# Graph aggregation with residual, then a top-two mixture-of-experts feed-forward

A Trainium2 kernel in raw Bass, and a series of changes to it. Each change is traced through the code, then its result is given.

The kernel writes one instruction queue per engine by hand and orders them only through semaphores. The first phase walks `NT` row tiles in groups of four: VectorE and ScalarE build a scaled incidence tile from `adj`, TensorE transposes and multiplies it, Pool adds the residual, and the rows are normalised, stored in `xtab` and scored by the router, while the expert weights are scaled and split into FP16 high and low parts. After a routing step on VectorE, the second phase loops over expert tiles of 256 slots with two-slot buffers indexed by `u = s % 2`. Pool gathers rows of `xtab` into `x_g`, TensorE, ScalarE and VectorE compute the two products, and Pool scatters `y` into `out` with an adding DMA. Most semaphores in the two loops count events per tile or per weight, so a wait names the count that the awaited one produces.

## The inputs

The reference program's inputs, by name, type and shape:

~~~text
x: float32 [4096, 256]
adj: float32 [4096, 4096]
L0_ffn_router_w: float32 [256, 8]
L0_ffn_router_b: float32 [8]
L0_ffn_w1: float32 [8, 256, 1024]
L0_ffn_b1: float32 [8, 1024]
L0_ffn_w2: float32 [8, 1024, 256]
L0_ffn_b2: float32 [8, 256]
~~~

## The kernel

This version passes the check below. Parts that the changes do not touch are left out, as marked.

~~~python
from contextlib import ExitStack
import concourse.bass as bass
from concourse import mybir
ALU = mybir.AluOpType
ACT = mybir.ActivationFunctionType
AX_X = mybir.AxisListType.X
F32 = mybir.dt.float32
F32R = mybir.dt.float32r
F16 = mybir.dt.float16
BF16 = mybir.dt.bfloat16
I32 = mybir.dt.int32
U32 = mybir.dt.uint32
RADD = bass.bass_isa.ReduceOp.add
P = 128
LN_EPS = 1e-5
HEAD_EPS = 1e-12
PAD_ROWS = 2 * P
TINY = 1e-30
W_TOP = 2.0 ** 14
H_TOP = 2.0 ** 15
X_SCALE = 256.0
def is_static(v):
    return isinstance(v, int)
def wait(eng, semaphore, value):
    if is_static(value) and value <= 0:
        return
    eng.wait_ge(semaphore, value)
def gnn_moe_kernel(nc, x, adj, router_w, router_b, w1, b1, w2, b2, out):
    N, D = x.shape
    E, _, F = w1.shape
    DC = D // P
    JC = N // P
    NT = N // P
    RING = 4
    GROUPS = 4
    GJ = JC // GROUPS
    GW = GJ * P
    XCH = 4
    XROW = 2 * D + 2 * E
    ctx = ExitStack()
    with ctx:
        def sb(name, shape, dt, stack=ctx):
            return stack.enter_context(nc.sbuf_tensor(name, shape, dt))
        def ps(name, shape, dt, stack=ctx):
            return stack.enter_context(nc.psum_tensor(name, shape, dt))
        def sem(name):
            return ctx.enter_context(nc.semaphore(name))
        W = F * D // P
        WH = W // 2
        FC = F // P
        TT = 2 * P
        EXPERT_TILES = 2 * N // TT + E - 1
        HALVES = 2 * EXPERT_TILES
        PADS = N + PAD_ROWS
        w_hl = nc.dram_tensor("split_weights", [E, 2, P, 2, W], F16, kind="Internal").ap()
        xtab = nc.dram_tensor("expert_inputs", [N, XROW // 2], U32, kind="Internal").ap()
# ... lines 57 to 112 left out
        w_junk = sb("w_junk", [P, WH], BF16, st2)
        w_sq = sb("w_sq", [P, 2], F32, st2)
        w_sum = sb("w_sum", [P, 1], F32, st2)
        w_tot = sb("w_tot", [P, 1], F32, st2)
        w_root = sb("w_root", [P, 1], F32, st2)
        w_cut = sb("w_cut", [P, 1], F32, st2)
        w_scale = sb("w_scale", [P, 1], F32, st2)
        tr_ps = ps("tr_ps", [P, 2, GW], F32, st2)
        acc_ps = ps("acc_ps", [P, 2, 2 * D], F32, st2)
        ep_ps = ps("ep_ps", [P, 512], F32, st2)
        lg_ps = ps("lg_ps", [P, 512], F32, st2)
        x_loaded = [sem(f"x_loaded{c}") for c in range(4)]
        adj_loaded = [sem(f"adj_loaded{a}") for a in range(RING)]
        res_loaded = [sem("res_loaded0"), sem("res_loaded1")]
        consts_loaded = sem("consts_loaded")
        ident_set = sem("ident_set")
        eps_set = sem("eps_set")
        constants_set = sem("constants_set")
        pool_waited = sem("pool_waited")
        ln_moments, ln_sdev, ln_scale, ln_scale_r, ln_chain = (
            sem("ln_moments"), sem("ln_sdev"), sem("ln_scale"), sem("ln_scale_r"), sem("ln_chain"))
        cur_f_ready, cur_hi_ready, cur_ready = sem("cur_f_ready"), sem("cur_hi_ready"), sem("cur_ready")
        mask_ready, count_ready, inc_ready = sem("mask_ready"), sem("count_ready"), sem("inc_ready")
        cnt_ready, root_ready, rclip_ready, rinv_ready = sem("cnt_ready"), sem("root_ready"), sem("rclip_ready"), sem("rinv_ready")
        transposed, hi_ready, lo_ready, multiplied = sem("transposed"), sem("hi_ready"), sem("lo_ready"), sem("multiplied")
        deg_ready, rdeg_ready, part_ready, part_x_ready = sem("deg_ready"), sem("rdeg_ready"), sem("part_ready"), sem("part_x_ready")
        x2_ready, x2_stats, x2_moments, sd_ready, rstd_ready, nmr_ready = (
            sem("x2_ready"), sem("x2_stats"), sem("x2_moments"), sem("sd_ready"), sem("rstd_ready"), sem("nmr_ready"))
        xn_ready, xhi_ready, xlo_ready, xnT_psum, xnT_ready = (
            sem("xn_ready"), sem("xhi_ready"), sem("xlo_ready"), sem("xnT_psum"), sem("xnT_ready"))
        logits_psum, logits_ready, top_ready, idx_ready = sem("logits_psum"), sem("logits_ready"), sem("top_ready"), sem("idx_ready")
        x2_stored = [sem("x2_stored0"), sem("x2_stored1")]
        xhl_stored = [sem("xhl_stored0"), sem("xhl_stored1")]
        w_loaded = [sem("w1_loaded"), sem("w2_loaded")]
        w_squared, w_summed, w_total, w_rooted, w_norm_ready, w_cut_ready, w_scale_ready = (
            sem("w_squared"), sem("w_summed"), sem("w_total"), sem("w_rooted"), sem("w_norm_ready"), sem("w_cut_ready"),
            sem("w_scale_ready"))
        w_scaled, w_hi_ready, w_parted, w_stored = sem("w_scaled"), sem("w_hi_ready"), sem("w_parted"), sem("w_stored")
        rows_stored = sem("rows_stored")
        st2.close()
# ... lines 153 to 161 left out
        SLOTS = 2 * NT
# ... lines 163 to 235 left out
        w_resident = sem("w_resident_experts")
        idx_copied = sem("idx_copied")
        gathered = [sem("gathered0"), sem("gathered1")]
        x_turned, x_t_ready, gate_copied = sem("x_turned"), sem("x_t_ready"), sem("gate_copied")
        product1, relu_ready, h_hi_ready, h_lo_ready = sem("product1"), sem("relu_ready"), sem("h_hi_ready"), sem("h_lo_ready")
        product2, y1_ready, y_ready = sem("product2"), sem("y1_ready"), sem("y_ready")
        s_idx_copied, scattered = sem("s_idx_copied"), sem("scattered")
        def spread(ap, shape):
            return ap.broadcast_to(shape)
        def experts_looped(eng, step):
            for s in range(3):
                step(s, s % 2)
            with eng.Fori(0, (EXPERT_TILES - 3) // 2) as i:
                step(i * 2 + 3, 1)
                step(i * 2 + 4, 0)
        def resident_weights(sp):
            sp.wait_ge(logits_ready, NT)
            sp.wait_ge(rows_stored, 1)
            sp.dma_start(b1_rows[:], b1.rearrange("e (c p) -> (e c) p", p=P)).then_inc(b1_loaded, 16)
            sp.dma_start(w_res[:, 0, :, :, :].rearrange("p m h w -> p m (h w)"), w_hl[0].rearrange("m p h w -> p m (h w)")
                         ).then_inc(w_arrived[0], 16)
            sp.wait_ge(zeroed, 1)
            sp.dma_start(out[N:PADS, :].rearrange("(h p) d -> p h d", p=P), zero_rows[:]).then_inc(pads_cleared, 16)
            sp.dma_start(b2_all[:].rearrange("p e d -> p (e d)"),
                         b2.rearrange("(o e) d -> o (e d)", o=1).broadcast_to([P, E * D])).then_inc(b2_loaded, 16)
            sp.wait_ge(comb_ready, 1)
            sp.dma_start(xtab[:, D:D + E].rearrange("(t p) e -> p t e", p=P), comb[:].bitcast(U32)
                         ).then_inc(comb_stored, 16)
            for e in range(1, E):
                sp.dma_start(w_res[:, e, :, :, :].rearrange("p m h w -> p m (h w)"), w_hl[e].rearrange("m p h w -> p m (h w)")
                             ).then_inc(w_arrived[e % 2], 16)
                sp.wait_ge(w_arrived[(e - 1) % 2], 16 * ((e - 1) // 2 + 1))
                sp.sem_inc(w_resident, 1)
            sp.wait_ge(w_arrived[(E - 1) % 2], 16 * ((E - 1) // 2 + 1))
            sp.sem_inc(w_resident, 1)
            sp.wait_ge(comb_stored, 16)
            sp.wait_ge(pads_cleared, 16)
        def dve_routing(dve):
            steps = [0]
            def link(ins):
                steps[0] += 1
                ins.then_inc(route, 1)
                dve.wait_ge(route, steps[0])
            TE = [P, NT, E]
            V = nc.vector
            dve.wait_ge(rows_stored, 1)
            dve.wait_ge(logits_ready, NT)
            dve.wait_ge(constants_set, 11)
            V.memset(zero_rows[:], 0.0).then_inc(zeroed, 1)
            for k in range(2):
                src = logits if k == 0 else rest
                link(V.tensor_reduce(best[:, k, :], src[:], AX_X, ALU.max))
                link(V.tensor_tensor(equal[:], src[:], spread(best[:, k, :].rearrange("p (t o) -> p t o", o=1), TE), ALU.is_equal))
                link(V.tensor_tensor(ranked[:], equal[:], spread(order_e[:].rearrange("p (o e) -> p o e", o=1), TE), ALU.mult))
                link(V.tensor_reduce(first[:], ranked[:], AX_X, ALU.max))
                link(V.tensor_tensor(chosen[:, k, :, :], ranked[:], spread(first[:].rearrange("p (t o) -> p t o", o=1), TE), ALU.is_equal))
                if k == 0:
                    link(V.scalar_tensor_tensor(rest[:], chosen[:, 0, :, :], -3.0e38, logits[:], ALU.mult, ALU.add))
            V.tensor_tensor(either[:], chosen[:, 0, :, :], chosen[:, 1, :, :], ALU.add).then_inc(chosen_ready, 1)
            V.tensor_tensor(gap[:], best[:, 1, :], best[:, 0, :], ALU.subtract).then_inc(gap_ready, 1)
            dve.wait_ge(ranks_ready, 1)
            link(V.tensor_copy(totals[:], total_ps[:, 0:NT * E].rearrange("p (t e) -> p e t", e=E)))
            flat = lambda a: a[:].rearrange("p e t -> p (e t)")
            link(V.tensor_tensor_scan(flat(running), ones_row[:, 0:NT * E], flat(totals), 0.0, ALU.mult, ALU.add))
            link(V.tensor_tensor(before[:], running[:], totals[:], ALU.subtract))
# ... lines 301 to 357 left out
            link(V.tensor_tensor(scatter_idx[:], idx_f[:], spread(pad_rows[:].rearrange("p (o h) -> p o h", o=1), [P, EXPERT_TILES, 2]), ALU.min))
            dve.sem_inc(routed, 1)
        def pe_routing(pe):
            pe.wait_ge(b1_loaded, 16)
# ... lines 362 to 375 left out
        def act_routing(act):
            act.wait_ge(gap_ready, 1)
            nc.scalar.activation(gap_exp[:], gap[:], ACT.Exp).then_inc(gap_exp_ready, 1)
            for q in range(4):
                act.wait_ge(half_ready, q + 1)
                j = slice(q * SLOTS // 4, (q + 1) * SLOTS // 4)
                nc.scalar.activation(half_val[:, j, 1, :], half_hot[:, q % 2, :, :], ACT.Copy, scale=lane_col[:, 0:1]
                                     ).then_inc(half_lo_ready, 1)
            act.wait_ge(b1_summed, 1)
            nc.scalar.activation(b_norm[:], bn_ps[:, 0:E], ACT.Sqrt).then_inc(b1_rooted, 1)
        def tile_e(eng, s):
            return eng.value_load(tile_expert[0:1, bass.ds(s, 1)], min_val=0, max_val=E - 1)
        def pe_experts(pe):
            pe.wait_ge(routed, 1)
            def turn(s, u):
                wait(pe, gathered[u], (s // 2 + 1) * 32 if is_static(s) else (s - u) * 16 + 32)
                wait(pe, x_t_ready, s)
                for hl in range(2):
                    for c in range(DC):
                        for half in range(2):
                            m = nc.tensor.transpose(xt_ps[:, hl, c, half * P:(half + 1) * P],
                                                    x_g[:, u, half, :].bitcast(F16)[:, hl * D + c * P:hl * D + (c + 1) * P], ident16[:])
                m.then_inc(x_turned, 1)
            def first_product(s, u):
                e = tile_e(pe, s)
                pe.wait_ge(w_resident, e + 1)
                pe.wait_ge(x_t_ready, s + 1)
                for f in range(FC):
                    if f % 2 == 0:
                        wait(pe, relu_ready, (s - 1) * FC + f + 2)
                    o = h_ps[:, f, :]
                    n = 0
# ... lines 408 to 415 left out
            def second_product(s, u):
                e = tile_e(pe, s)
                pe.wait_ge(h_lo_ready, s * 2 + 2)
                wait(pe, y1_ready, s - 1)
                for half in range(2):
                    n = 0
# ... lines 422 to 428 left out
            def step(s, u):
                turn(s, u)
                if not is_static(s) or s >= 2:
                    second_product(s - 2, u)
                first_product(s, u)
# ... lines 434 to 436 left out
        def act_experts(act):
            act_routing(act)
            act.wait_ge(routed, 1)
            def step(s, u):
                e = tile_e(act, s)
                for f in range(FC):
                    if f % 2 == 0:
                        act.wait_ge(product1, s * (FC // 2) + f // 2 + 1)
                    if f % (FC // 2) == 0:
                        wait(act, h_lo_ready, (s - 1) * 2 + f // (FC // 2) + 1)
                    nc.scalar.activation(h_f[:, f, :], h_ps[:, f, :], ACT.Relu, bias=b1s[:, bass.ds(e, 1), f],
                                         scale=ch[:, bass.ds(e, 1)]).then_inc(relu_ready, 1)
                    if f % (FC // 2) == FC // 2 - 1:
                        act.wait_ge(relu_ready, s * FC + f + 1)
                        if f < FC // 2:
                            wait(act, product2, s - 1)
                        fs = slice(f + 1 - FC // 2, f + 1)
                        nc.scalar.activation(h_hl[:, u, 0, fs, :], h_f[:, fs, :], ACT.Copy).then_inc(h_hi_ready, 1)
            experts_looped(act, step)
        def dve_experts(dve):
            dve.wait_ge(routed, 1)
            dve.wait_ge(b2_loaded, 16)
            def combine(s, u):
                e = tile_e(dve, s)
                dve.wait_ge(product2, s + 1)
                wait(dve, y_ready, s)
                nc.vector.scalar_tensor_tensor(y1[:], y_ps[:, u, :, :], c2[:, bass.ds(e, 1)],
                                               spread(b2_all[:, bass.ds(e, 1), :], [P, 2, D]), ALU.mult, ALU.add
                                               ).then_inc(y1_ready, 1)
                dve.wait_ge(y1_ready, s + 1)
                wait(dve, scattered, (s - 1) * 32)
                for half in range(2):
                    m = nc.vector.tensor_scalar(y[:, u, half, :], y1[:, half, :], tile_gate[:, u, half:half + 1], None, ALU.mult)
                m.then_inc(y_ready, 1)
            def step(s, u):
                dve.wait_ge(x_turned, s + 1)
                flat4 = lambda a: a.rearrange("p h c t -> p (h c t)")
                nc.vector.tensor_copy(flat4(x_t[:]), flat4(xt_ps[:])).then_inc(x_t_ready, 1)
                if not is_static(s) or s >= 2:
                    combine(s - 2, u)
                e = tile_e(dve, s)
                wait(dve, y_ready, s - 1)
                nc.vector.tensor_copy(tile_gate[:, u, :].rearrange("p (h o) -> p h o", o=1),
                                      x_g[:, u, :, :].bitcast(F32)[:, :, bass.ds(e + D, 1)]).then_inc(gate_copied, 1)
                for h in range(2):
                    dve.wait_ge(h_hi_ready, s * 2 + h + 1)
                    fs = slice(h * FC // 2, (h + 1) * FC // 2)
                    nc.vector.tensor_tensor(h_hl[:, u, 1, fs, :], h_f[:, fs, :], h_hl[:, u, 0, fs, :], ALU.subtract
                                            ).then_inc(h_lo_ready, 1)
            experts_looped(dve, step)
            combine(EXPERT_TILES - 2, (EXPERT_TILES - 2) % 2)
            combine(EXPERT_TILES - 1, (EXPERT_TILES - 1) % 2)
        def pool_experts(pool):
            pool.wait_ge(routed, 1)
            pool.wait_ge(comb_stored, 16)
            pool.wait_ge(pads_cleared, 16)
            def gather(s, u):
                wait_apart(pool, gate_copied, s - 1)
                wait_apart(pool, x_turned, s - 1)
                nc.gpsimd.tensor_copy(g_idx[:, u, :], gather_idx[:, bass.ds(s, 1), :].rearrange("p o h -> p (o h)")
                                      ).then_inc(idx_copied, 1)
                wait_apart(pool, idx_copied, s + 1)
                for half in range(2):
                    nc.gpsimd.indirect_dma_start(x_g[:, u, half, :], None, xtab[:, :],
                                                 bass.IndirectOffsetOnAxis(ap=g_idx[:, u, half:half + 1], axis=0)
                                                 ).then_inc(gathered[u], 16)
            def scatter(s, u):
                wait_apart(pool, scattered, s * 32)
                nc.gpsimd.tensor_copy(s_idx[:, u, :], scatter_idx[:, bass.ds(s, 1), :].rearrange("p o h -> p (o h)")
                                      ).then_inc(s_idx_copied, 1)
                wait_apart(pool, s_idx_copied, s + 1)
                wait_apart(pool, y_ready, s + 1)
                for half in range(2):
                    nc.gpsimd.indirect_dma_start(out[:, :], bass.IndirectOffsetOnAxis(ap=s_idx[:, u, half:half + 1], axis=0),
                                                 y[:, u, half, :], None, compute_op=ALU.add).then_inc(scattered, 16)
            def step(s, u):
                gather(s, u)
                if not is_static(s) or s >= 3:
                    scatter(s - 3, (u + 1) % 2)
            experts_looped(pool, step)
            for s in range(EXPERT_TILES - 3, EXPERT_TILES):
                scatter(s, s % 2)
            pool.wait_ge(scattered, EXPERT_TILES * 32)
        block = ctx.enter_context(nc.Block())
        def tiles_looped(eng, step, first, last):
            for i in range(first):
                for u in range(4):
                    step(4 * i + u, u, i)
            with eng.Fori(first, NT // 4 - last) as i:
                for u in range(4):
                    step(i * 4 + u, u, i)
            for i in range(NT // 4 - last, NT // 4):
                for u in range(4):
                    step(4 * i + u, u, i)
        @block.sync
        def _(sp):
            def load_x(c):
                if c >= 4:
                    sp.wait_ge(cur_f_ready, XCH * (c - 3))
                sp.dma_start(x_in[:, c % 4, :, :], x[c * XCH * P:(c + 1) * XCH * P, :].rearrange("(t p) d -> p t d", p=P)
                             ).then_inc(x_loaded[c % 4], 16)
            def load_adj(t, u):
                wait(sp, transposed, GROUPS * (t - RING) + GROUPS)
                sp.dma_start(adj_t[:, u, :], adj[bass.ds(t * P, P), :]).then_inc(adj_loaded[u], 16)
            def load_res(t, u):
                wait(sp, part_x_ready, t - 1)
                sp.dma_start(x_res[:, u % 2, :], x[bass.ds(t * P, P), :]).then_inc(res_loaded[u % 2], 16)
            def load_weights(e, which):
                n = e * 2 + which
                if is_static(n) and n == 0:
                    sp.wait_ge(cur_ready, NT // XCH)
                wait(sp, w_parted, (n - 2) * 2 + 2)
                src = (w1[bass.ds(e, 1), :, :].rearrange("o (c p) f -> p (o c) f", p=P) if which == 0 else
                       w2[bass.ds(e, 1), :, :].rearrange("o (c p) d -> p (o c) d", p=P))
                sp.dma_start(w_in[:, which, :].rearrange("p (c f) -> p c f", c=DC if which == 0 else FC), src
                             ).then_inc(w_loaded[which], 16)
            def store_weights(e, which):
                sp.wait_ge(w_parted, (e * 2 + which) * 2 + 2)
                sp.dma_start(w_hl[bass.ds(e, 1), which, :, :, :].rearrange("o p h w -> p (o h) w"), w_parts[:]
                             ).then_inc(w_stored, 16)
            def step(t, u, i):
                if not is_static(t) or t + 3 < NT:
                    load_adj(t + 3, (u + 3) % 4)
                load_res(t, u)
                if u == 0:
                    load_weights(i, 0)
                    if not is_static(i) or i >= 1:
                        store_weights(i - 1, 0)
                if u == 2:
                    load_weights(i, 1)
                    if not is_static(i) or i >= 1:
                        store_weights(i - 1, 1)
            for c in range(4):
                load_x(c)
            load_adj(0, 0)
            for c in range(4, NT // XCH):
                load_x(c)
            load_adj(1, 1)
            load_adj(2, 2)
            tiles_looped(sp, step, 1, 1)
            store_weights(E - 1, 0)
            store_weights(E - 1, 1)
            sp.wait_ge(w_stored, 16 * 2 * E)
            resident_weights(sp)
        def wait_apart(pool, semaphore, value):
            if is_static(value) and value <= 0:
                return
            pool.wait_ge(semaphore, value)
            pool.sem_inc(pool_waited, 1)
        @block.gpsimd
        def _(pool):
            nc.gpsimd.memset(ident[:], 0.0).then_inc(ident_set, 1)
            pool.wait_ge(ident_set, 1)
            nc.gpsimd.affine_select(out=ident[:], in_=ident[:], compare_op=ALU.not_equal, fill=1.0, base=0,
                                    pattern=[[-1, P]], channel_multiplier=1).then_inc(ident_set, 1)
            def numbers(a, pattern, base, across):
                nc.gpsimd.iota(a, pattern, base=base, channel_multiplier=across, allow_small_or_imprecise_dtypes=True
                               ).then_inc(constants_set, 1)
            pool.wait_ge(ident_set, 2)
            nc.gpsimd.tensor_copy(ident16[:], ident[:]).then_inc(constants_set, 1)
            numbers(lanes[:], [[1, P]], 0, 0)
            numbers(lanes_b[:], [[1, P]], 0, 0)
            numbers(lane_col[:], [[0, 1]], 0, 1)
            numbers(order_e[:], [[-1, E]], E, 0)
            numbers(tok_hi[:], [[0, 2], [-1, NT]], 2 * N // P, 0)
            numbers(pad_rows[:], [[P, 2]], N, 1)
            nc.gpsimd.memset(ones_b[:], 1.0).then_inc(constants_set, 1)
            nc.gpsimd.memset(ones_f[:], 1.0).then_inc(constants_set, 1)
            nc.gpsimd.memset(ones_row[:], 1.0).then_inc(constants_set, 1)
            pool.wait_ge(constants_set, 10)
            nc.gpsimd.affine_select(out=earlier[:], in_=ones_b[:], compare_op=ALU.is_gt, fill=0.0, base=0,
                                    pattern=[[1, P]], channel_multiplier=-1).then_inc(constants_set, 1)
            for c in range(NT // XCH):
                pool.wait_ge(cur_hi_ready, c + 1)
                nc.gpsimd.tensor_tensor(cur[:, c * XCH:(c + 1) * XCH, 1, :], cur_f[:, c % 2, :, :],
                                        cur32[:, c * XCH:(c + 1) * XCH, 0, :], ALU.subtract).then_inc(cur_ready, 1)
            def sum_squares(e, which):
                n = e * 2 + which
                pool.wait_ge(w_squared, n * 2 + 2)
                nc.gpsimd.tensor_tensor(w_sum[:], w_sq[:, 0:1], w_sq[:, 1:2], ALU.add).then_inc(w_summed, 1)
                wait_apart(pool, w_summed, n + 1)
                nc.gpsimd.partition_all_reduce(w_tot[:], w_sum[:], P, RADD).then_inc(w_total, 1)
            def split_weights(e, which):
                n = e * 2 + which
                wait(pool, w_stored, n * 16)
                for h in range(2):
                    cols = slice(h * WH, (h + 1) * WH)
                    wait_apart(pool, w_scaled, n * 2 + h + 1)
                    nc.gpsimd.tensor_copy(w_parts[:, 0, cols], w_in[:, which, cols]).then_inc(w_hi_ready, 1)
                    pool.wait_ge(w_hi_ready, n * 2 + h + 1)
                    nc.gpsimd.tensor_tensor(w_parts[:, 1, cols], w_in[:, which, cols], w_parts[:, 0, cols], ALU.subtract
                                            ).then_inc(w_parted, 1)
            def epilogue(t, u):
                pool.wait_ge(part_ready, t + 1)
                wait(pool, res_loaded[u % 2], (t // 2 + 1) * 16 if is_static(t) else ((t - u % 2) * 8 + 16))
                nc.gpsimd.tensor_tensor(part[:, u % 2, :], part[:, u % 2, :], x_res[:, u % 2, :], ALU.add
                                        ).then_inc(part_x_ready, 1)
            def low(t, u):
                pool.wait_ge(xhi_ready, t + 1)
                nc.gpsimd.tensor_tensor(xhl[:, u % 2, 1, :], xn[:, u % 2, :], xhl[:, u % 2, 0, :], ALU.subtract
                                        ).then_inc(xlo_ready, 1)
            def step(t, u, i):
                epilogue(t, u)
                if not is_static(t) or t >= 1:
                    low(t - 1, u - 1)
                if u == 2:
                    split_weights(i, 0)
                if u == 0 and (not is_static(i) or i >= 1):
                    split_weights(i - 1, 1)
                if u == 1:
                    sum_squares(i, 0)
                if u == 3:
                    sum_squares(i, 1)
            tiles_looped(pool, step, 1, 1)
            split_weights(E - 1, 1)
            low(NT - 1, 3)
            pool_experts(pool)
        @block.scalar
        def _(act):
# ... lines 656 to 658 left out
            def ln_root(c):
                act.wait_ge(ln_moments, XCH * (c + 1))
                nc.scalar.activation(sdev[:, c % 2, :], mom[:, c % 2, :, 1], ACT.Sqrt, bias=eps_c[:, 0:1]
                                     ).then_inc(ln_sdev, 1)
# ... lines 663 to 677 left out
            def count(t, u, g):
                act.wait_ge(mask_ready, t * GROUPS + g + 1)
                m = mask[:, u % 2, g * GW:(g + 1) * GW]
                nc.scalar.activation(m, m, ACT.Copy, accum_out=cnt4[:, u % 2, g:g + 1]).then_inc(count_ready, 1)
            def sqrt_count(t, u):
                act.wait_ge(cnt_ready, t + 1)
                nc.scalar.activation(root[:, u % 2:u % 2 + 1], cnt[:, u % 2:u % 2 + 1], ACT.Sqrt).then_inc(root_ready, 1)
            def split_hi(t, u, g):
                act.wait_ge(transposed, t * GROUPS + g + 1)
                wait(act, multiplied, t * GROUPS + g - 1)
                nc.scalar.activation(inc_hi[:, g % 2, :], tr_ps[:, g % 2, :], ACT.Copy).then_inc(hi_ready, 1)
            def add_half(t, u):
                b = u % 2
                act.wait_ge(multiplied, (t + 1) * GROUPS)
                act.wait_ge(rdeg_ready, t + 1)
                nc.scalar.activation(part[:, b, :], acc_ps[:, b, D:2 * D], ACT.Copy, scale=rdeg[:, b:b + 1]
                                     ).then_inc(part_ready, 1)
            def root_variance(t, u):
                act.wait_ge(x2_moments, t + 1)
                nc.scalar.activation(sd_b[:], mom_b[:, 1:2], ACT.Sqrt, bias=eps_c[:, 0:1]).then_inc(sd_ready, 1)
            def normalise(t, u):
                b = u % 2
                act.wait_ge(nmr_ready, t + 1)
                wait(act, xlo_ready, t - 1)
                nc.scalar.activation(xn[:, b, :], x2[:, b, :], ACT.Identity, bias=nmr_b[:, 0:1], scale=rstd_b[:, 0:1]
                                     ).then_inc(xn_ready, 1)
                act.wait_ge(xn_ready, t + 1)
                if not is_static(t) or t >= 2:
                    wait(act, xhl_stored[b], (t - b) * 8)
                nc.scalar.activation(xhl[:, b, 0, :], xn[:, b, :], ACT.Copy).then_inc(xhi_ready, 1)
            def copy_transposed(t):
                act.wait_ge(xnT_psum, t + 1)
                nc.scalar.activation(xnT[:].rearrange("p c t -> p (c t)"), ep_ps[:, 0:D], ACT.Copy
                                     ).then_inc(xnT_ready, 1)
            def store(t, u):
                b = u % 2
                act.wait_ge(x2_ready, t + 1)
                act.dma_start(out[bass.ds(t * P, P), :], x2[:, b, :]).then_inc(x2_stored[b], 16)
            def store_input(t, u):
                b = u % 2
                act.wait_ge(xlo_ready, t + 1)
                act.dma_start(xtab[bass.ds(t * P, P), 0:D], xhl[:, b, :, :].rearrange("p h d -> p (h d)").bitcast(U32)
                              ).then_inc(xhl_stored[b], 16)
            def square_weights(e, which, h):
                n = e * 2 + which
                if h == 0:
                    act.wait_ge(w_loaded[which], e * 16 + 16)
                    wait(act, w_total, n)
                wait(act, w_squared, n * 2 + h)
                nc.scalar.activation(w_junk[:], w_in[:, which, h * WH:(h + 1) * WH], ACT.Square,
                                     accum_out=w_sq[:, h:h + 1]).then_inc(w_squared, 1)
            def root_weights(e, which):
                act.wait_ge(w_total, e * 2 + which + 1)
                nc.scalar.activation(w_root[:], w_tot[:], ACT.Sqrt).then_inc(w_rooted, 1)
            def scale_weights(e, which, h):
                if h == 0:
                    act.wait_ge(w_scale_ready, e * 2 + which + 1)
                cols = w_in[:, which, h * WH:(h + 1) * WH]
                nc.scalar.activation(cols, cols, ACT.Copy, scale=w_scale[:, 0:1]).then_inc(w_scaled, 1)
            def weights(u, i, g):
                if u % 2 == 1 and g % 2 == 1:
                    square_weights(i, u // 2, g // 2)
                if u % 2 == 0 and (u == 2 or not is_static(i) or i >= 1):
                    e = i if u == 2 else i - 1
                    if g == 0:
                        root_weights(e, (u // 2 + 1) % 2)
                    if g % 2 == 1:
                        scale_weights(e, (u // 2 + 1) % 2, g // 2)
# ... lines 746 to 750 left out
            def step(t, u, i):
                behind = lambda k: not is_static(t) or t >= k
                ahead = lambda k: not is_static(t) or t + k < NT
                for g in range(GROUPS):
                    split_hi(t, u, g)
                    if g == 0 and behind(1):
                        add_half(t - 1, u - 1)
                    if g == 0 and ahead(1):
                        count(t + 1, u + 1, GROUPS - 1)
                    if g >= 1 and ahead(2):
                        count(t + 2, u, g - 1)
                    if g == 0 and behind(2):
                        normalise(t - 2, u - 2)
                    if g == 2 and ahead(1):
                        sqrt_count(t + 1, u + 1)
                    if g == 2 and behind(1):
                        store(t - 1, u - 1)
                    if g == 2 and behind(2):
                        copy_transposed(t - 2)
                        store_input(t - 2, u - 2)
                    if g == 3 and behind(1):
                        root_variance(t - 1, u - 1)
                    weights(u, i, g)
# ... lines 774 to 785 left out
            for b in range(2):
                act.wait_ge(x2_stored[b], 16 * (NT // 2))
                act.wait_ge(xhl_stored[b], 16 * (NT // 2))
            act.sem_inc(rows_stored, 1)
            act_experts(act)
        @block.vector
        def _(dve):
# ... lines 793 to 807 left out
            def mask_of(t, u, g):
                if g == 0:
                    dve.wait_ge(adj_loaded[u % 4], (t // 4 + 1) * 16 if is_static(t) else (t - u % 4) * 4 + 16)
                wait(dve, inc_ready, (t - 2) * GROUPS + g + 1)
                nc.vector.tensor_scalar(mask[:, u % 2, g * GW:(g + 1) * GW], adj_t[:, u % 4, g * GW:(g + 1) * GW],
                                        0.0, None, ALU.is_gt).then_inc(mask_ready, 1)
            def head_scale(t, u):
                b = u % 2
                dve.wait_ge(count_ready, (t + 1) * GROUPS)
                nc.vector.tensor_reduce(cnt[:, b:b + 1], cnt4[:, b, :], AX_X, ALU.add).then_inc(cnt_ready, 1)
            def head_scale2(t, u):
                b = u % 2
                dve.wait_ge(root_ready, t + 1)
                nc.vector.tensor_scalar(rclip[:, b:b + 1], root[:, b:b + 1], HEAD_EPS, None, ALU.max).then_inc(rclip_ready, 1)
                dve.wait_ge(rclip_ready, t + 1)
                nc.vector.reciprocal(rinv[:, b:b + 1], rclip[:, b:b + 1]).then_inc(rinv_ready, 1)
            def incidence(t, u, g):
                if g == 0:
                    dve.wait_ge(rinv_ready, t + 1)
                a = adj_t[:, u % 4, g * GW:(g + 1) * GW]
                nc.vector.scalar_tensor_tensor(a, mask[:, u % 2, g * GW:(g + 1) * GW], rinv[:, u % 2:u % 2 + 1], a,
                                               ALU.mult, ALU.add, accum_out=deg4[:, u % 2, g:g + 1]).then_inc(inc_ready, 1)
            def degree(t, u):
                b = u % 2
                dve.wait_ge(inc_ready, (t + 1) * GROUPS)
                nc.vector.tensor_reduce(deg[:, b:b + 1], deg4[:, b, :], AX_X, ALU.add).then_inc(deg_ready, 1)
                dve.wait_ge(deg_ready, t + 1)
                nc.vector.reciprocal(rdeg[:, b:b + 1], deg[:, b:b + 1]).then_inc(rdeg_ready, 1)
            def split_lo(t, u, g):
                dve.wait_ge(hi_ready, t * GROUPS + g + 1)
                nc.vector.tensor_tensor(inc_lo[:, g % 2, :], tr_ps[:, g % 2, :], inc_hi[:, g % 2, :].bitcast(F32),
                                        ALU.subtract).then_inc(lo_ready, 1)
            def residual(t, u):
                b = u % 2
                dve.wait_ge(part_x_ready, t + 1)
                if not is_static(t) or t >= 2:
                    wait(dve, x2_stored[b], (t - b) * 8)
                nc.vector.scalar_tensor_tensor(x2[:, b, :], acc_ps[:, b, 0:D], rdeg[:, b:b + 1], part[:, b, :],
                                               ALU.mult, ALU.add).then_inc(x2_ready, 1)
                dve.wait_ge(x2_ready, t + 1)
                nc.vector.bn_stats(st_b[:], x2[:, b, :]).then_inc(x2_stats, 1)
            def moments(t):
                nc.vector.bn_aggr(mom_b[:], st_b[:]).then_inc(x2_moments, 1)
            def norm_scale(t):
                dve.wait_ge(sd_ready, t + 1)
                nc.vector.tensor_scalar(sd_s[:], sd_b[:], 1.0 / X_SCALE, None, ALU.mult).then_inc(rstd_ready, 1)
                dve.wait_ge(rstd_ready, 2 * t + 1)
                nc.vector.reciprocal(rstd_b[:], sd_s[:]).then_inc(rstd_ready, 1)
                dve.wait_ge(rstd_ready, 2 * t + 2)
                nc.vector.scalar_tensor_tensor(nmr_b[:], mom_b[:, 0:1], -1.0, rstd_b[:], ALU.mult, ALU.mult
                                               ).then_inc(nmr_ready, 1)
            def weight_scale(e, which):
                n = e * 2 + which
                dve.wait_ge(w_rooted, n + 1)
                nc.vector.tensor_scalar(w_norm[:, which, bass.ds(e, 1)], w_root[:], TINY, None, ALU.max).then_inc(w_norm_ready, 1)
                nc.vector.tensor_scalar(w_cut[:], w_root[:], TINY, 1.0 / W_TOP, ALU.max, ALU.mult).then_inc(w_cut_ready, 1)
                dve.wait_ge(w_cut_ready, n + 1)
                nc.vector.reciprocal(w_scale[:], w_cut[:]).then_inc(w_scale_ready, 1)
            def router(t):
                dve.wait_ge(logits_psum, t + 1)
                if is_static(t) and t == 0:
                    dve.wait_ge(consts_loaded, 32)
                lt = logits[:, bass.ds(t, 1), :].rearrange("p o e -> p (o e)")
                nc.vector.scalar_tensor_tensor(lt, lg_ps[:, 0:E], 1.0 / X_SCALE, rb[:], ALU.mult, ALU.add
                                               ).then_inc(logits_ready, 1)
            for g in range(GROUPS):
                mask_of(0, 0, g)
# ... lines 875 to 880 left out
            def step(t, u, i):
                behind = lambda k: not is_static(t) or t >= k
                ahead = lambda k: not is_static(t) or t + k < NT
                for g in range(GROUPS):
                    split_lo(t, u, g)
                    if g <= 1:
                        incidence(t, u, g + 2)
                    if g == 0 and behind(3):
                        router(t - 3)
                    if g == 1 and behind(1):
                        residual(t - 1, u - 1)
                    if g == 2 and behind(1):
                        dve.wait_ge(x2_stats, t)
                    if g == 3 and ahead(1):
# ... lines 895 to 923 left out
        def _(pe):
            pe.wait_ge(ident_set, 2)
            def transposes(t, u, g):
                wait(pe, inc_ready, t * GROUPS + g + 1)
                wait(pe, lo_ready, t * GROUPS + g - 1)
                for j in range(GJ):
                    m = nc.tensor.transpose(tr_ps[:, g % 2, j * P:(j + 1) * P],
                                            adj_t[:, u % 4, (g * GJ + j) * P:(g * GJ + j + 1) * P], ident[:])
                m.then_inc(transposed, 1)
            def products(t, u, g):
                wait(pe, lo_ready, t * GROUPS + g + 1)
                if is_static(t) and t == 0:
                    pe.wait_ge(cur_ready, (g + 1) * GJ // XCH)
                if g == 0:
                    wait(pe, x2_ready, t - 1)
                acc = acc_ps[:, u % 2, :]
                for j in range(GJ):
                    jc = g * GJ + j
                    def with_hi():
                        return nc.tensor.matmul(acc, inc_hi[:, g % 2, j * P:(j + 1) * P],
                                                cur[:, jc, :, :].rearrange("p h d -> p (h d)"),
                                                start=(jc == 0), stop=(jc == JC - 1))
                    def with_lo():
                        return nc.tensor.matmul(acc[:, 0:D], inc_lo[:, g % 2, j * P:(j + 1) * P], cur[:, jc, 0, :],
                                                start=False, stop=False)
# ... lines 949 to 955 left out
            def epilogue_transpose(t, u):
                pe.wait_ge(xn_ready, t + 1)
                wait(pe, xnT_ready, t)
                for c in range(DC):
                    m = nc.tensor.transpose(ep_ps[:, c * P:(c + 1) * P], xn[:, u % 2, c * P:(c + 1) * P], ident[:])
                m.then_inc(xnT_psum, 1)
            def epilogue_logits(t, u):
                pe.wait_ge(xnT_ready, t + 1)
                if is_static(t) and t == 0:
                    pe.wait_ge(consts_loaded, 32)
                wait(pe, logits_ready, t)
                for c in range(DC):
                    m = nc.tensor.matmul(lg_ps[:, 0:E], xnT[:, c, :], rw[:, c, :], start=(c == 0), stop=(c == DC - 1))
                m.then_inc(logits_psum, 1)
# ... lines 970 to 987 left out
_INS = ["x", "adj", "L0_ffn_router_w", "L0_ffn_router_b", "L0_ffn_w1", "L0_ffn_b1", "L0_ffn_w2", "L0_ffn_b2"]
def kernel(**inputs):
# ... lines 990 to 994 left out
    for name in _INS:
        a = _np.ascontiguousarray(inputs[name])
        arrays[f"in_{name}_dram"] = a
        args.append(nc.dram_tensor(f"in_{name}_dram", a.shape, mybir.dt.from_np(a.dtype), kind="ExternalInput").ap())
    n, d = inputs["x"].shape
    args.append(nc.dram_tensor("out_0_dram", (n + PAD_ROWS, d), F32, kind="ExternalOutput").ap())
# ... lines 1001 to 1004 left out
~~~

## The check

Each version is built for the chip and then run in the instruction-level simulator with its race detector on. The run must end, and the outputs must be finite and agree with the reference within bounds. A version can fail by a data race (a PSUM bank conflict among them), a semaphore race, a deadlock, NaN or inf, wrong values, a read of memory that it has not written, or a refusal by the build. The simulator fills memory that was never written with NaN and refuses most reads of bytes that still belong to an earlier tile.

## Change 1, to the kernel above

~~~diff
--- before.py
+++ after.py
@@ -491,21 +491,21 @@
             pool.wait_ge(comb_stored, 16)
             pool.wait_ge(pads_cleared, 16)
             def gather(s, u):
-                wait_apart(pool, gate_copied, s - 1)
-                wait_apart(pool, x_turned, s - 1)
+                wait(pool, gate_copied, s - 1)
+                wait(pool, x_turned, s - 1)
                 nc.gpsimd.tensor_copy(g_idx[:, u, :], gather_idx[:, bass.ds(s, 1), :].rearrange("p o h -> p (o h)")
                                       ).then_inc(idx_copied, 1)
-                wait_apart(pool, idx_copied, s + 1)
+                pool.wait_ge(idx_copied, s + 1)
                 for half in range(2):
                     nc.gpsimd.indirect_dma_start(x_g[:, u, half, :], None, xtab[:, :],
                                                  bass.IndirectOffsetOnAxis(ap=g_idx[:, u, half:half + 1], axis=0)
                                                  ).then_inc(gathered[u], 16)
             def scatter(s, u):
-                wait_apart(pool, scattered, s * 32)
+                wait(pool, scattered, s * 32)
                 nc.gpsimd.tensor_copy(s_idx[:, u, :], scatter_idx[:, bass.ds(s, 1), :].rearrange("p o h -> p (o h)")
                                       ).then_inc(s_idx_copied, 1)
-                wait_apart(pool, s_idx_copied, s + 1)
-                wait_apart(pool, y_ready, s + 1)
+                pool.wait_ge(s_idx_copied, s + 1)
+                pool.wait_ge(y_ready, s + 1)
                 for half in range(2):
                     nc.gpsimd.indirect_dma_start(out[:, :], bass.IndirectOffsetOnAxis(ap=s_idx[:, u, half:half + 1], axis=0),
                                                  y[:, u, half, :], None, compute_op=ALU.add).then_inc(scattered, 16)
~~~

In `gather` and `scatter`, the change replaces every `wait_apart` with a plain wait on the same semaphore and value, dropping the `pool_waited` increment after each. Two things are to be checked: whether the consecutive waits on `s_idx_copied` and `y_ready` both hold before `scatter`'s DMAs start, and whether `gate_copied` and `x_turned` both reach `s - 1` before `gather` refills `x_g[:, u]`.

`scatter` places `pool.wait_ge(s_idx_copied, s + 1)` and `pool.wait_ge(y_ready, s + 1)` in a row on Pool's queue. Each stalls the queue until its own semaphore is high enough, and no printed line lowers either, so the first still holds when the second passes. `s_idx_copied` gains 1 per `scatter`, so `s + 1` includes the copy just above. `y_ready` gains 1 per `combine`, on the second `tensor_scalar`, which sits behind the first in VectorE's strict FIFO queue, so both halves of `y[:, u]` are covered. No printed line waits on `pool_waited`.

`u` is `s % 2`, so `gather(s)` refills the slot of tile `s - 2`. Its readers are the transposes of `turn(s - 2, u)`, whose last one brings `x_turned` to `s - 1`, and the `tile_gate` copy, which brings `gate_copied` to `s - 1`. Both waits ask for exactly that count. For `s` = 0 and 1 they are skipped, and no earlier tile used the slot. The refill starts after both readers are done.

Verdict: it passes the check.

Result: the version passed the check.

## Change 2, on top of change 1

~~~diff
--- before.py
+++ after.py
@@ -128,7 +128,6 @@
         ident_set = sem("ident_set")
         eps_set = sem("eps_set")
         constants_set = sem("constants_set")
-        pool_waited = sem("pool_waited")
         ln_moments, ln_sdev, ln_scale, ln_scale_r, ln_chain = (
             sem("ln_moments"), sem("ln_sdev"), sem("ln_scale"), sem("ln_scale_r"), sem("ln_chain"))
         cur_f_ready, cur_hi_ready, cur_ready = sem("cur_f_ready"), sem("cur_hi_ready"), sem("cur_ready")
@@ -578,11 +577,6 @@
             store_weights(E - 1, 1)
             sp.wait_ge(w_stored, 16 * 2 * E)
             resident_weights(sp)
-        def wait_apart(pool, semaphore, value):
-            if is_static(value) and value <= 0:
-                return
-            pool.wait_ge(semaphore, value)
-            pool.sem_inc(pool_waited, 1)
         @block.gpsimd
         def _(pool):
             nc.gpsimd.memset(ident[:], 0.0).then_inc(ident_set, 1)
@@ -614,14 +608,16 @@
                 n = e * 2 + which
                 pool.wait_ge(w_squared, n * 2 + 2)
                 nc.gpsimd.tensor_tensor(w_sum[:], w_sq[:, 0:1], w_sq[:, 1:2], ALU.add).then_inc(w_summed, 1)
-                wait_apart(pool, w_summed, n + 1)
+                pool.wait_ge(w_summed, n + 1)
+                pool.wait_ge(ident_set, 2)
                 nc.gpsimd.partition_all_reduce(w_tot[:], w_sum[:], P, RADD).then_inc(w_total, 1)
             def split_weights(e, which):
                 n = e * 2 + which
                 wait(pool, w_stored, n * 16)
                 for h in range(2):
                     cols = slice(h * WH, (h + 1) * WH)
-                    wait_apart(pool, w_scaled, n * 2 + h + 1)
+                    pool.wait_ge(w_scaled, n * 2 + h + 1)
+                    pool.wait_ge(ident_set, 2)
                     nc.gpsimd.tensor_copy(w_parts[:, 0, cols], w_in[:, which, cols]).then_inc(w_hi_ready, 1)
                     pool.wait_ge(w_hi_ready, n * 2 + h + 1)
                     nc.gpsimd.tensor_tensor(w_parts[:, 1, cols], w_in[:, which, cols], w_parts[:, 0, cols], ALU.subtract
~~~

The change deletes `pool_waited` and `wait_apart`, and in `sum_squares` and `split_weights` puts a plain wait followed by a wait on `ident_set` in their place. Two things are to be checked: whether `partition_all_reduce` starts only after `w_sum` is written, with the `ident_set` wait standing between, and whether `split_weights` reads `w_in` only after `w_scaled` has reached `n * 2 + h + 1`.

The `tensor_tensor` in `sum_squares` writes `w_sum` and adds 1 to `w_summed`. It runs for `which` 0 at `u == 1` and `which` 1 at `u == 3`, so the call for `n` makes the count `n + 1`. The plain wait asks for that number. It is needed, because the GPSIMD page of the Trainium skill says that consecutive Pool instructions are no barrier between the eight cores, and the reduction crosses partitions. `ident_set` got its two increments from the first `memset` and `affine_select`, and Pool waited for 2 before copying `ident16`; the added wait passes at once and leaves the `w_summed` wait in force.

`scale_weights` adds 1 to `w_scaled` per half. ScalarE takes `which` 0 at `u` = 2 and `which` 1 at the following `u` = 0 (for the last expert, in no printed line), with `h` 0 at `g` = 1 and `h` 1 at `g` = 3. Half `h` of weight `n` is increment `n * 2 + h + 1`, the value Pool awaits before `tensor_copy` reads `w_in[:, which, cols]`. Neither Pool body calls `wait_apart` any more.

Verdict: it passes the check.

Result: the version passed the check.

## Change 3, to the kernel above

~~~diff
--- before.py
+++ after.py
@@ -501,11 +501,11 @@
                                                  bass.IndirectOffsetOnAxis(ap=g_idx[:, u, half:half + 1], axis=0)
                                                  ).then_inc(gathered[u], 16)
             def scatter(s, u):
-                wait_apart(pool, scattered, s * 32)
+                wait(pool, scattered, s * 32)
                 nc.gpsimd.tensor_copy(s_idx[:, u, :], scatter_idx[:, bass.ds(s, 1), :].rearrange("p o h -> p (o h)")
                                       ).then_inc(s_idx_copied, 1)
-                wait_apart(pool, s_idx_copied, s + 1)
-                wait_apart(pool, y_ready, s + 1)
+                pool.wait_ge(s_idx_copied, s + 1)
+                pool.wait_ge(y_ready, s + 1)
                 for half in range(2):
                     nc.gpsimd.indirect_dma_start(out[:, :], bass.IndirectOffsetOnAxis(ap=s_idx[:, u, half:half + 1], axis=0),
                                                  y[:, u, half, :], None, compute_op=ALU.add).then_inc(scattered, 16)
@@ -614,7 +614,8 @@
                 n = e * 2 + which
                 pool.wait_ge(w_squared, n * 2 + 2)
                 nc.gpsimd.tensor_tensor(w_sum[:], w_sq[:, 0:1], w_sq[:, 1:2], ALU.add).then_inc(w_summed, 1)
-                wait_apart(pool, w_summed, n + 1)
+                pool.wait_ge(w_summed, n + 1)
+                pool.wait_ge(ident_set, 2)
                 nc.gpsimd.partition_all_reduce(w_tot[:], w_sum[:], P, RADD).then_inc(w_total, 1)
             def split_weights(e, which):
                 n = e * 2 + which
~~~

The change gives `scatter` plain waits, and gives `sum_squares` a plain wait on `w_summed` followed by one on `ident_set`, leaving `wait_apart` in `gather` and `split_weights`. Two things are to be checked: whether `s_idx_copied` and `y_ready` both hold before `scatter`'s DMAs read `s_idx` and `y`, and whether `partition_all_reduce` reads `w_sum` only after its `tensor_tensor` has finished.

In `scatter(s, u)` the copy into `s_idx[:, u, :]` adds 1 to `s_idx_copied`, and `combine(s, u)` adds 1 to `y_ready` on its second `tensor_scalar`, the later of two in VectorE's FIFO queue. Pool awaits `s + 1` on each before either DMA is issued, and both counts only rise, so index and data are complete together. The slot itself is free earlier: two DMAs of 16 per tile make `s * 32` the full total of all earlier scatters. At `s` = 0, which comes inside the loop, that wait asks for 0 and passes at once, since none has been issued; at `s` = 1 it asks for 32.

In `sum_squares` the `tensor_tensor` is the only printed line that increments `w_summed`, once per `n`. The wait for `n + 1` stands between it and `partition_all_reduce`, so all cores have written `w_sum` first. `ident_set` has been at 2 since before `ident16` was copied, so the extra wait neither blocks nor releases anything. `wait_apart` and `pool_waited` stay defined for `gather` and `split_weights`, which still call it.

Verdict: it passes the check.

Result: the version passed the check.

## Change 4, on top of change 2

~~~diff
--- before.py
+++ after.py
@@ -474,7 +474,6 @@
                 if not is_static(s) or s >= 2:
                     combine(s - 2, u)
                 e = tile_e(dve, s)
-                wait(dve, y_ready, s - 1)
                 nc.vector.tensor_copy(tile_gate[:, u, :].rearrange("p (h o) -> p h o", o=1),
                                       x_g[:, u, :, :].bitcast(F32)[:, :, bass.ds(e + D, 1)]).then_inc(gate_copied, 1)
                 for h in range(2):
~~~

The change removes the wait on `y_ready` at `s - 1` that stood before the copy into `tile_gate` in the vector engine's `step`. Two things are to be checked: whether `combine(s - 2, u)` is ordered to finish reading `tile_gate[:, u, :]` before the copy overwrites it, and whether the remaining `y_ready` wait in `combine` still protects `y1` from being rewritten while it is read.

VectorE's `step(s, u)` calls `combine(s - 2, u)` and then copies the gate column into `tile_gate[:, u, :]`. Take `s` = 2, `u` = 0. `combine(0, 0)` writes `y1`, waits for `y1_ready` at 1 and issues two `tensor_scalar` instructions that read `tile_gate[:, 0, 0:1]` and `tile_gate[:, 0, 1:2]`. Only the second increments `y_ready`. Past the `tile_e` load, the next Vector instruction is now the copy that writes both columns. The waits passed in this step are `x_turned` at 3, `product2` at 1 and `y1_ready` at 1, and the last vouches for nothing past `scalar_tensor_tensor`. The `y_ready` wait inside `combine(0, 0)` has value 0 and is skipped.

`y1` keeps its guard: `combine(s, u)` awaits `y_ready` at `s`, the count after all earlier combines, before rewriting it. That wait comes in the following step, after the copy.

The VectorE page of the Trainium skill calls the gap between Vector instructions no data fence. It reports no measurement of a write after a read, but the race detector requires an order, and the write to `tile_gate` has none against the first `tensor_scalar`.

Verdict: it fails with a data race.

Result: the version failed with a data race.

~~~text
RaceCondition: Single-core race (core 0)
WRITE(tile_gate) without proper synchronization with prior op READ(tile_gate) which is DVE instruction #976, but this WRITE is only synchronized with DVE instructions through #975.
Prior Instruction I-2982 : DVE TensorScalarPtr wait:S[y1_ready]>=1 out=[dt.float32@y_set:[[1024, 128], [1, 256]]] in=[dt.float32@y1_set:[[512, 128], [1, 256]], dt.float32@tile_gate_set:[[4, 128], [1, 1]]] op0=AluOpType.mult reverse0=False op1=AluOpType.bypass reverse1=False apply_transpose=False is_tensor_scalar_addr=False is_scalar_tensor_tensor=False is_tensor_tensor_scan=False negate_second_output=False 
Current Instruction I-2993 : DVE TensorCopy out=[dt.float32@tile_gate_set:[[4, 128], [1, 2]]] in=[dt.float32@x_gathered_set:R[DVE_tmp_2998][[1056, 128], [264, 2]]]  update:S[gate_copied]++1
~~~

## Change 5, to the kernel above

~~~diff
--- before.py
+++ after.py
@@ -279,7 +279,6 @@
             TE = [P, NT, E]
             V = nc.vector
             dve.wait_ge(rows_stored, 1)
-            dve.wait_ge(logits_ready, NT)
             dve.wait_ge(constants_set, 11)
             V.memset(zero_rows[:], 0.0).then_inc(zeroed, 1)
             for k in range(2):
~~~

The change removes the wait on `logits_ready` at `NT` from the start of `dve_routing`, leaving the waits on `rows_stored` and `constants_set`. Two things are to be checked: whether the last `router` write to `logits` is ordered before the first `tensor_reduce` reads it, and whether the memset of `zero_rows` touches only bytes whose earlier users, those in `st2` included, have finished.

`router(t)` writes `logits[:, t, :]` on VectorE and adds 1 to `logits_ready`. It first waits for `logits_psum` at `t + 1`, and TensorE's `epilogue_logits(t)` awaited `logits_ready` at `t` before those matmuls. Through that chain, passing `logits_psum` at `NT` shows VectorE that `NT - 1` writes are complete. The last one, into `logits[:, NT - 1, :]`, is vouched for only by `logits_ready` at `NT`. `rows_stored` comes from ScalarE after the `x2_stored` and `xhl_stored` totals, and those stores need `x2` and `xhl`, never a logit. `constants_set` at 11 comes from Pool's set-up. The first `tensor_reduce` reads all of `logits`, so its read is unordered against the last `router` write.

Which `st2` bytes `zero_rows` reuses, if any, is not printed; its memset does not touch `logits`, and VectorE does not await `zeroed` before the reduce, so it supplies no order either. The VectorE page of the Trainium skill reports that one intervening Vector instruction removed such stale reads on the chip; here it is the check's demand for synchronisation that is broken, as a race on `logits`.

Verdict: it fails with a data race.

Result: the version failed with a data race.

~~~text
RaceCondition: Single-core race (core 0)
READ(logits) without proper synchronization with prior op WRITE(logits) which is DVE instruction #897, but this READ is only synchronized with DVE instructions through #896.
Prior Instruction I-2801 : DVE TensorScalarPtr wait:S[logits_psum]>=32 out=[dt.float32@logits_set+248:[[256, 128], [1, 8]]] in=[dt.float32@lg_ps_set:[[512, 128], [1, 8]], 0.00390625, dt.float32@rb_set:[[8, 128], [1, 8]]] op0=AluOpType.mult reverse0=False op1=AluOpType.add reverse1=False apply_transpose=False is_tensor_scalar_addr=False is_scalar_tensor_tensor=True is_tensor_tensor_scan=False negate_second_output=False  update:S[logits_ready]++1
[cut]
~~~

## Change 6, to the kernel above

~~~diff
--- before.py
+++ after.py
@@ -475,7 +475,6 @@
                 if not is_static(s) or s >= 2:
                     combine(s - 2, u)
                 e = tile_e(dve, s)
-                wait(dve, y_ready, s - 1)
                 nc.vector.tensor_copy(tile_gate[:, u, :].rearrange("p (h o) -> p h o", o=1),
                                       x_g[:, u, :, :].bitcast(F32)[:, :, bass.ds(e + D, 1)]).then_inc(gate_copied, 1)
                 for h in range(2):
~~~

The change drops the vector engine's wait on `y_ready` before it copies the gate column of `x_g` into `tile_gate`. Two things are to be checked: whether the `tensor_scalar` reads of `tile_gate[:, u, :]` in `combine(s - 2, u)` are ordered before that copy writes the same slot, and whether each later `combine` still finds `y1` free through its own `y_ready` wait.

`tile_gate` has two slots. Slot `u` is read by the two `tensor_scalar` instructions of `combine(s - 2, u)`, one per `half`, and is then overwritten by the `tensor_copy` of the same `step(s, u)`. `y_ready` reaches `s - 1` only on the `half` 1 instruction. Without the deleted line, what stands before the copy in this step is `x_turned` at `s + 1`, which comes ahead of both reads, and the waits inside `combine(s - 2, u)`: `product2` at `s - 1`, `y_ready` at `s - 2`, `y1_ready` at `s - 1` and `scattered`. `y_ready` at `s - 2` covers combines up to `s - 3`, whose last one used the other slot. `y1_ready` covers the write of `y1`. Already at `s` = 2 the copy into slot 0 follows the `half` 0 read of slot 0 with no wait between them.

`y1` is not exposed: each `combine(s, u)` after the first still awaits `y_ready` at `s` before its `scalar_tensor_tensor` writes.

Both instructions share VectorE's queue, and no skill page reports chip damage from a write after a read there. Between two such Vector instructions the race detector takes queue order alone as no proof of completion, so the write to `tile_gate` races with that read.

Verdict: it fails with a data race.

Result: the version failed with a data race.

~~~text
RaceCondition: Single-core race (core 0)
WRITE(tile_gate) without proper synchronization with prior op READ(tile_gate) which is DVE instruction #976, but this WRITE is only synchronized with DVE instructions through #975.
Prior Instruction I-3008 : DVE TensorScalarPtr wait:S[y1_ready]>=1 out=[dt.float32@y_set:[[1024, 128], [1, 256]]] in=[dt.float32@y1_set:[[512, 128], [1, 256]], dt.float32@tile_gate_set:[[4, 128], [1, 1]]] op0=AluOpType.mult reverse0=False op1=AluOpType.bypass reverse1=False apply_transpose=False is_tensor_scalar_addr=False is_scalar_tensor_tensor=False is_tensor_tensor_scan=False negate_second_output=False 
Current Instruction I-3019 : DVE TensorCopy out=[dt.float32@tile_gate_set:[[4, 128], [1, 2]]] in=[dt.float32@x_gathered_set:R[DVE_tmp_3024][[1056, 128], [264, 2]]]  update:S[gate_copied]++1
~~~
